# A change to a kernel

A Trainium2 kernel in raw Bass. Each change is traced through the code before it is run; then its result is given, and at the end why.

## The inputs

From the reference program:

~~~python
kernel_name = 'mk_xattn_ffn_d1_seqx_r8_773ff0'
~~~

The reference program's inputs, by name, type and shape:

~~~text
x: float32 [8, 128, 128]
ctx_1024: float32 [8, 128, 128]
L0_xattn_Wq: float32 [128, 128]
L0_xattn_bq: float32 [128]
L0_xattn_Wk: float32 [128, 128]
L0_xattn_bk: float32 [128]
L0_xattn_Wv: float32 [128, 128]
L0_xattn_bv: float32 [128]
L0_xattn_Wo: float32 [128, 128]
L0_xattn_bo: float32 [128]
L0_ffn_ln_gamma: float32 [128]
L0_ffn_ln_beta: float32 [128]
L0_ffn_gate_w: float32 [8, 128]
L0_ffn_w1: float32 [8, 256, 128]
L0_ffn_w2: float32 [8, 128, 256]
~~~

## The kernel

This version passes the check below. Parts that the changes do not touch are left out, as marked.

~~~python
from contextlib import ExitStack
import concourse.bass as bass
from concourse import mybir
F32 = mybir.dt.float32
F32R = mybir.dt.float32r
BF16 = mybir.dt.bfloat16
I32 = mybir.dt.int32
ALU = mybir.AluOpType
ACT = mybir.ActivationFunctionType
AX_X = mybir.AxisListType.X
P = 128
B, S, D = 8, 128, 128
H, DK = 16, 8
G = H // 2
E, F = 8, 256
FH = F // P
# ... lines 17 to 20 left out
VW = DK + 1
WIN = 128
# ... lines 23 to 30 stand in the diff
        def sem(name):
# ... lines 32 to 37 stand in the diff
        gate_sb = pk[:, 3 * D + 4:3 * D + 4 + E]
        pv = sb("pv", [P, 2 * D])
        wv_sb, wo_sb = pv[:, 0:D], pv[:, D:2 * D]
        rw = sb("rw", [P, 2 * D + E * E])
        bv_sb, bo_sb = rw[:, 0:D], rw[:, D:2 * D]
        low_sb = rw[:, 2 * D:2 * D + E * E]
        id_bf = sb("id_bf", [P, P], BF16)
        ones_mat = sb("ones_mat", [P, P])
        stats1 = sb("stats1", [P, B, 6])
        mv1 = sb("mv1", [P, B, 2])
# ... lines 48 to 60 stand in the diff
        v_st = [sb(f"v_st{u}", [P, VCOLS]) for u in range(2)]
        mx = [sb(f"mx{u}", [P, 2, G]) for u in range(2)]
        nm = [sb(f"nm{u}", [P, 2, 2, G], BF16) for u in range(2)]
        nm_T = [sb(f"nm_T{u}", [4 * G, S], BF16) for u in range(2)]
        prob = [sb(f"prob{h}", [P, 2, G // 2, S]) for h in range(2)]
        rden = sb("rden", [P, 2, H // 2])
        o_n = [sb(f"o_n{u}", [P, D]) for u in range(2)]
        o_T = [sb(f"o_T{u}", [P, S]) for u in range(2)]
# ... lines 69 to 72 left out
        xf_T = sb("xf_T", [P, B * S])
        stats3 = sb("stats3", [P, B, 6])
        mv3 = sb("mv3", [P, B, 2])
        rs3 = sb("rs3", [P, 2, B])
        xf_hi = sb("xf_hi", [P, B * S], F32R)
        xf_lo = sb("xf_lo", [P, B * S], F32R)
        gb = sb("gb", [P, 2, E])
        lg = sb("lg", [P, 4, B, E])
        lmax, lsum, lrec = sb("lmax", [P, B]), sb("lsum", [P, B]), sb("lrec", [P, B])
        pr = sb("pr", [P, B, E])
# ... lines 83 to 94 stand in the diff
        ps_o = [ps[:, 4 + h, :] for h in range(2)]
        ps_a, ps_b = ps[:, 6, :], ps[:, 7, :]
        ps_nm = ps_a[0:4 * G, 0:S // 2].bitcast(BF16)
        ps_xT = ps_b[:, 384:512]
# ... lines 99 to 104 stand in the diff
        in_kones = sem("in_kones")
        filled_c, filled_k, filled_q, filled_v, filled_1 = sem("filled_c"), sem("filled_k"), sem("filled_q"), sem("filled_v"), sem("filled_1")
        id_ready, warm_done = sem("id_ready"), sem("warm_done")
        st1_done, mv1_done, rstd1_done, xn_done = sem("st1_done"), sem("mv1_done"), sem("rstd1_done"), sem("xn_done")
        pool_step = sem("pool_step")
        xnT_done, xnT_sb = sem("xnT_done"), sem("xnT_sb")
        proj_done = [sem(f"proj{n}_done") for n in range(4)]
        hi_done = [sem(f"hi{n}_done") for n in range(4)]
        rest_done = [sem(f"rest{n}_done") for n in range(4)]
        mid_done = [sem(f"mid{n}_done") for n in range(4)]
        lo_done = [sem(f"lo{n}_done") for n in range(4)]
        stack_k = [sem(f"stack_k{h}") for h in range(2)]
        stack_q = [sem(f"stack_q{h}") for h in range(2)]
        vproj_done, v_done = sem("vproj_done"), sem("v_done")
        v_in = [sem(f"v_in{u}") for u in range(2)]
        kst_done, qst_done = sem("kst_done"), sem("qst_done")
        row_in = [sem(f"row_in{u}") for u in range(2)]
        s_done, max_done, nmh_done, nm_done, nmT_done, nmT_sb = (
            sem(n) for n in ("s_done", "max_done", "nmh_done", "nm_done", "nmT_done", "nmT_sb"))
        t_done, p_done, av_done, rden_done, on_done = (
            sem(n) for n in ("t_done", "p_done", "av_done", "rden_done", "on_done"))
        oT_done, oT_sb, op_done, x1_done, st2_done, mv2_done, rstd2_done, xf_done, st3_done = (
            sem(n) for n in ("oT_done", "oT_sb", "op_done", "x1_done", "st2_done", "mv2_done", "rstd2_done",
# ... lines 128 to 140 stand in the diff
            if not isinstance(n, int) or n > 0:
                eng.wait_ge(s, n)
        def both(t, c):
            return 2 * t + c
        def attention_steps(step):
            def run(eng):
                for c in range(2):
                    step(0, c, c)
                with eng.Fori(1, B // 2 - 1) as t:
                    for c in range(2):
                        step(t, c, 2 + c)
# ... lines 152 to 157 stand in the diff
            for h in range(2):
                a = slice(HALF * S * h, HALF * S * (h + 1))
                sp.dma_start(x_all[:, HALF * h:HALF * (h + 1), :], x_v[:, HALF * h:HALF * (h + 1), :])\
                    .then_inc(in_x[h], 16)
                if h == 0:
                    sp.dma_start(pk[:, :], pack_k).then_inc(in_pk, 16)
                sp.dma_start(ctx_T[:, a], ctxT[:, a]).then_inc(in_ctx[h], 16)
# ... lines 165 to 170 stand in the diff
                        if seg_part[s] == want:
                            sp.wait_ge(s_ready, 1)
                            sp.wait_ge(fill, 1 + h)
                            dst = res[s:P:DK, :, HALF * h:HALF * (h + 1), :].rearrange("p g b n -> p g (b n)")
                            src = part[:, want, HALF * S * h:HALF * S * (h + 1)]
                            sp.dma_start(dst, src).then_inc(done, 16)
            segments(k_part, k_res, K_SEG_PART, 0, hi_done[0], mid_done[0], lo_done[0], filled_k, stack_k[0])
            segments(q_part, q_res, Q_SEG_PART, 0, hi_done[1], mid_done[1], lo_done[1], filled_q, stack_q[0])
            def load_v(t, c):
                u = c % 2
                after(sp, av_done, 2 * both(t, c) - 2)
                sp.dma_start(v_st[u][:, :], v_res[:, both(t, c), :]).then_inc(v_in[u], 16)
            def rows(t, c):
                u = c % 2
                sp.wait_ge(nmT_sb, both(t, c) + 1)
# ... lines 186 to 219 stand in the diff
            steps = [0]
            def chained(ins, t=None):
                steps[0] += 1
                ins.then_inc(pool_step, 1)
                pool.wait_ge(pool_step, steps[0])
            for i, value in enumerate((EPS, -0.5, -1.0)):
                nc.gpsimd.memset(consts[:, i, :], value).then_inc(filled_c, 1)
            pool.wait_ge(filled_c, 3)
            nc.gpsimd.memset(q_res[:, :, 0:HALF, :].bitcast(I32), 0).then_inc(filled_q, 1)
            def inv_root(w, var, count):
                n = w.shape[2]
                count(nc.gpsimd.tensor_tensor(w[:, 0, :], var, consts[:, 0, 0:n], ALU.add))
                return nc.gpsimd.tensor_tensor(w[:, 1, :], w[:, 0, :], consts[:, 1, 0:n], ALU.pow)
            def half1(w, h):
                return w[:, :, HALF * h:HALF * (h + 1)]
            def root1(h):
                pool.wait_ge(mv1_done, HALF * (h + 1))
                inv_root(half1(rs1, h), mv1[:, HALF * h:HALF * (h + 1), 1], chained).then_inc(rstd1_done, 1)
            root1(0)
            nc.gpsimd.memset(v_res[:, 0:HALF, :], 1.0).then_inc(filled_v, 1)
            nc.gpsimd.memset(k_res[:, :, HALF:B, :].bitcast(I32), 0).then_inc(filled_k, 1)
            pool.wait_ge(filled_k, 2)
            for j in range(2):
                nc.gpsimd.dma_start(k_res[64 * j + 6:64 * j + 8, :, :, :], ones).then_inc(in_kones, 16)
            root1(1)
            nc.gpsimd.memset(q_res[:, :, HALF:B, :].bitcast(I32), 0).then_inc(filled_q, 1)
            nc.gpsimd.memset(v_res[:, HALF:B, :], 1.0).then_inc(filled_v, 1)
            nc.gpsimd.memset(ones_mat[:, :], 1.0).then_inc(filled_1, 1)
            pool.wait_ge(xn_done, B)
            pool.wait_ge(in_rw, 16)
# ... lines 250 to 255 stand in the diff
                u = c % 2
                b = both(t, c)
                pool.wait_ge(mv2_done, b + 1)
                k = [0]
                def count(ins):
                    k[0] += 1
                    ins.then_inc(pool_step, 1)
                    pool.wait_ge(pool_step, b * CHAIN2 + (base + k[0]))
                after(pool, xf_done, b - 1)
                count(inv_root(rs2[u], mv2[u][:, 1:2], count))
                count(nc.gpsimd.tensor_tensor(rs2[u][:, 2, :], mv2[u][:, 0:1], consts[:, 2, 0:1], ALU.mult))
                nc.gpsimd.tensor_tensor(rs2[u][:, 3, :], rs2[u][:, 2, :], rs2[u][:, 1, :], ALU.mult)\
                    .then_inc(rstd2_done, 1)
                assert k[0] == CHAIN2, k[0]
            def x_lo(t, c):
                b = both(t, c)
                pool.wait_ge(xT_sb, b + 1)
                nc.gpsimd.tensor_tensor(xf_lo[:, bass.ds(b * S, S)], xf_T[:, bass.ds(b * S, S)], xf_hi[:, bass.ds(b * S, S)],
# ... lines 274 to 290 stand in the diff
                act.wait_ge(proj_done[n], 1)
                nc.scalar.activation(part[:, 0, HALF * S * h:HALF * S * (h + 1)], ps[:, bank, :], ACT.Identity,
                                     bias=bias).then_inc(hi_done[n], 1)
            def mid_part(n, part, h):
                act.wait_ge(rest_done[n], 1)
                nc.scalar.activation(part[:, 1, HALF * S * h:HALF * S * (h + 1)], rest[:, n, :],
                                     ACT.Identity).then_inc(mid_done[n], 1)
            def xnT_copy(h):
                act.wait_ge(xnT_done, h + 1)
                nc.scalar.activation(xn_T[:, HALF * S * h:HALF * S * (h + 1)], ps[:, 1 + 4 * h, :],
                                     ACT.Identity).then_inc(xnT_sb, 1)
            act.wait_ge(filled_c, 1)
            nc.scalar.activation(warm[:, :], consts[:, 0, 0:1], ACT.Exp).then_inc(warm_done, 1)
# ... lines 304 to 320 left out
            def rows_out(t, c):
# ... lines 322 to 324 left out
                nc.scalar.activation(nm_T[c % 2][:, :], ps_nm, ACT.Identity).then_inc(nmT_sb, 1)
            def oT_copy(t, c):
                b = both(t, c)
                act.wait_ge(oT_done, b + 1)
                nc.scalar.activation(o_T[c % 2][:, :], ps_oT, ACT.Identity).then_inc(oT_sb, 1)
            def x_T(t, c):
                b = both(t, c)
                act.wait_ge(xT_done, b + 1)
                nc.scalar.activation(xf_hi[:, bass.ds(b * S, S)], ps_xT, ACT.Identity).then_inc(xhi_done, 1)
                nc.scalar.activation(xf_T[:, bass.ds(b * S, S)], ps_xT, ACT.Identity).then_inc(xT_sb, 1)
            def k_copy(t, c, h):
                after(act, t_done, 2 * (both(t, c) - 2) + h + 1)
# ... lines 337 to 342 stand in the diff
            k_copy(0, 0, 0)
            k_copy(0, 0, 1)
            mid_part(2, k_part, 1)
            xnT_copy(1)
            k_copy(0, 1, 0)
            k_copy(0, 1, 1)
            hi_part(3, 5, bq_sb, q_part, 1)
# ... lines 350 to 355 stand in the diff
                    mid_part(3, q_part, 1)
                if b + 2 < B:
# ... lines 358 to 369 left out
            attention_steps(step)(act)
            last = B // 2 - 1
# ... lines 372 to 394 stand in the diff
            def stats(h):
                dve.wait_ge(in_x[h], 16)
                for b in range(HALF * h, HALF * (h + 1)):
                    nc.vector.bn_stats(stats1[:, b, :], x_all[:, b, :]).then_inc(st1_done, 1)
                for b in range(HALF * h, HALF * (h + 1)):
                    dve.wait_ge(st1_done, b + 1)
                    nc.vector.bn_aggr(mv1[:, b, :], stats1[:, b, :]).then_inc(mv1_done, 1)
            def normal(h):
                dve.wait_ge(rstd1_done, h + 1)
                for b in range(HALF * h, HALF * (h + 1)):
                    nc.vector.tensor_scalar(xn[:, b, :], x_all[:, b, :], mv1[:, b, 0:1], rs1[:, 1, b:b + 1],
                                            ALU.subtract, ALU.mult).then_inc(xn_done, 1)
# ... lines 407 to 415 left out
            def values(h):
# ... lines 417 to 419 left out
                nc.vector.tensor_tensor(
# ... lines 421 to 423 left out
                    ALU.add).then_inc(v_done, 1)
# ... lines 425 to 433 left out
            nc.vector.tensor_copy(id_bf[:, :], id_sb).then_inc(id_ready, 1)
# ... lines 435 to 438 left out
            nc.vector.tensor_scalar(gb[:, 0, :], gate_sb, gam_sb, None, ALU.mult).then_inc(gb_done, 1)
            nc.vector.tensor_scalar(gb[:, 1, :], gate_sb, bet_sb, None, ALU.mult).then_inc(gb_done, 1)
# ... lines 441 to 450 left out
            def minus(t, c):
# ... lines 452 to 455 left out
                nc.vector.tensor_scalar(nm[u][:, :, 0, :], mx[u][:, :, :], -1.0, None, ALU.mult).then_inc(nmh_done, 1)
# ... lines 457 to 460 left out
            def norm(t, c):
# ... lines 462 to 465 left out
                nc.vector.reciprocal(rden[:, :, :], acc[:, :, :, DK]).then_inc(rden_done, 1)
                dve.wait_ge(rden_done, b + 1)
                nc.vector.tensor_tensor(
                    o_n[c % 2][:, :].rearrange("p (a h d) -> p a h d", a=2, d=DK), acc[:, :, :, 0:DK],
                    rden[:, :, :].rearrange("p a (h o) -> p a h o", o=1).broadcast_to([P, 2, H // 2, DK]), ALU.mult)\
                    .then_inc(on_done, 1)
            def residual(t, c):
# ... lines 473 to 477 left out
                nc.vector.tensor_tensor(x_all[:, b, :], ps_op, x_all[:, b, :], ALU.add).then_inc(x1_done, 1)
            def stats_x1(t, c):
# ... lines 480 to 483 left out
                nc.vector.bn_stats(stats2[u][:, :], x_all[:, b, :]).then_inc(st2_done, 1)
                dve.wait_ge(xb_done, 1)
                dve.wait_ge(st2_done, b + 1)
                nc.vector.bn_aggr(mv2[u][:, :], stats2[u][:, :]).then_inc(mv2_done, 1)
            def stats_xf(t, c):
                b = both(t, c)
# ... lines 490 to 503 stand in the diff
            maxima(0, 1, 0)
            maxima(0, 1, 1)
            minus(0, 1)
# ... lines 507 to 512 stand in the diff
                    q_copy(t, c + 2, 0)
                if b >= 1:
# ... lines 515 to 524 left out
                    stats_x1(t, c - 1)
                if b >= 2:
# ... lines 527 to 613 stand in the diff
                nc.tensor.matmul(ps[:, bank, :], w, src[:, HALF * S * h:HALF * S * (h + 1)],
                                 start=True, stop=True).then_inc(proj_done[n], 1)
            def turn(h):
                for b in range(HALF * h, HALF * (h + 1)):
                    pe.wait_ge(xn_done, b + 1)
                    i = b % HALF
                    last = nc.tensor.transpose(ps[:, 1 + 4 * h, 128 * i:128 * i + 128], xn[:, b, :], id_sb)
                last.then_inc(xnT_done, 1)
            def vproj(h):
                for b in range(HALF * h, HALF * (h + 1)):
                    i = b % HALF
                    last = nc.tensor.matmul(ps[:, 3 + 4 * h, 128 * i:128 * i + 128], ctx_T[:, S * b:S * b + S],
                                            wv_sb, start=True, stop=True)
                last.then_inc(vproj_done, 1)
# ... lines 628 to 643 left out
            def scores(t, c, h):
# ... lines 645 to 649 left out
                for i in range(4):
                    for j in range(2):
                        last = nc.tensor.matmul(ps_s[:, j, i, :], q_st[u][rows64(j), 4 * h + i, :],
                                                k_st[u][rows64(j), 4 * h + i, :], start=True, stop=True)
                last.then_inc(s_done, 1)
            def scores_T(t, c, h):
# ... lines 656 to 660 left out
                for i in range(4):
                    for j in range(2):
                        last = nc.tensor.matmul(ps_t[:, j, i, :], k_st[u][rows64(j), 4 * h + i, :],
                                                q_st[u][rows64(j), 4 * h + i, :], start=True, stop=True)
                last.then_inc(t_done, 1)
# ... lines 666 to 669 left out
            def products(t, c, h, at=None, between=None):
# ... lines 671 to 676 left out
                for i in range(8):
# ... lines 678 to 680 left out
                    last = nc.tensor.matmul(ps_o[h][:, VW * i:VW * i + WIN], prob[h][:, head % 2, head // 2 % 4, :],
                                            v_st[c % 2][:, VW * head:VW * head + WIN], start=True, stop=True)
                last.then_inc(av_done, 1)
            def out_T(t, c):
                b = both(t, c)
                pe.wait_ge(on_done, b + 1)
                after(pe, x1_done, b)
                nc.tensor.transpose(ps_oT, o_n[c % 2][:, :], id_sb).then_inc(oT_done, 1)
            def out_proj(t, c):
                pe.wait_ge(oT_sb, both(t, c) + 1)
                nc.tensor.matmul(ps_op, o_T[c % 2][:, :], wo_sb, start=True, stop=True).then_inc(op_done, 1)
            def turn_x(t, c, ahead):
# ... lines 693 to 698 stand in the diff
            scores(0, 1, 0)
# ... lines 700 to 705 stand in the diff
                else:
                    products(t, c - 1, 1, 2 if b + 1 < B else None, lambda: minus_T(t, c + 1))
# ... lines 708 to 716 left out
                        scores(t, c + 2, 1)
                products(t, c, 0, 4, between)
# ... lines 719 to 782 stand in the diff
    import concourse.bacc as bacc
    from concourse.bass_utils import run_bass_kernel_spmd as run
    a = {k: np.asarray(v) for k, v in inputs.items()}
    head_major = lambda w: w.reshape(w.shape[0], G, 2, DK).transpose(0, 2, 3, 1).reshape(w.shape[0], D)
    arrays = {
        "x": a["x"],
        "ctxT": a["ctx_1024"].reshape(B * S, D).T,
# ... lines 790 to 794 left out
        "row": np.concatenate([a["L0_xattn_bv"], a["L0_xattn_bo"],
                               np.tril(np.ones((E, E), np.float32), -1).reshape(-1)])[None, :],
        "w1T": a["L0_ffn_w1"].transpose(0, 2, 1),
        "w2T": a["L0_ffn_w2"].transpose(0, 2, 1).reshape(E, FH, P, D).transpose(0, 2, 1, 3),
        "ones": np.ones((2, B * G * S), np.float32).astype(ml_dtypes.bfloat16),
    }
    arrays = {k: np.ascontiguousarray(v) for k, v in arrays.items()}
# ... lines 802 to 808 stand in the diff
~~~

## The check

Each version is built for the chip and then run in the instruction-level simulator with its race detector on. The run must end, and the outputs must be finite and agree with the reference within bounds. A version can fail by a data race, a semaphore race, a deadlock, NaN or inf, wrong values, a read of memory that it has not written, or a refusal by the build. The simulator fills memory that was never written with NaN and refuses most reads of bytes that still belong to an earlier tile.

## Change 1, to the kernel above

~~~diff
--- before.py
+++ after.py
@@ -23,8 +23,10 @@
 VCOLS = H * VW + WIN - VW
 HALF = 4
 CH = 2
+CB = B // CH
+N = CB * S
 UNITS = E * CH
-def build(nc, x, ctxT, pack_k, pack_v, row, w1T, w2T, ones, out):
+def build(nc, x, ctxT, pack_k, pack_v, row, w1T, w2T, ones, comb_d, out):
     with ExitStack() as ctx:
         def sb(name, shape, dt=F32):
             return ctx.enter_context(nc.sbuf_tensor(name, shape, dt))
@@ -32,6 +34,14 @@
             return ctx.enter_context(nc.semaphore(name))
         x_all = sb("x_all", [P, B, D])
         ctx_T = sb("ctx_T", [P, B * S])
+        xn = sb("xn", [P, B, D])
+        xn_T = sb("xn_T", [P, B * S])
+        k_part = sb("k_part", [P, 3, B * S], BF16)
+        q_part = sb("q_part", [P, 3, B * S], BF16)
+        rest = sb("rest", [P, 4, HALF * S])
+        h_sb = [rest[:, FH * u:FH * (u + 1), :] for u in range(2)]
+        h_hi = [sb(f"h_hi{u}", [P, FH, N], F32R) for u in range(2)]
+        h_lo = [sb(f"h_lo{u}", [P, FH, N], F32R) for u in range(2)]
         pk = sb("pk", [P, 3 * D + 4 + E])
         wk_sb, wq_sb, id_sb = (pk[:, D * i:D * i + D] for i in range(3))
         bk_sb, bq_sb, gam_sb, bet_sb = (pk[:, 3 * D + i:3 * D + i + 1] for i in range(4))
@@ -48,13 +58,9 @@
         consts = sb("consts", [P, 3, B])
         warm = sb("warm", [P, 1])
         rs1 = sb("rs1", [P, 2, B])
-        xn = sb("xn", [P, B, D])
-        xn_T = sb("xn_T", [P, B * S])
-        k_part = sb("k_part", [P, 3, B * S], BF16)
-        q_part = sb("q_part", [P, 3, B * S], BF16)
-        rest = sb("rest", [P, 4, HALF * S])
         k_res = sb("k_res", [P, G, B, S], BF16)
         q_res = sb("q_res", [P, G, B, S], BF16)
+        cb = k_res[:, :, :, :].rearrange("p g b n -> p (g b n)").bitcast(F32).rearrange("p (e n) -> p e n", n=N)
         v_res = sb("v_res", [P, B, VCOLS])
         k_st = [sb(f"k_st{u}", [P, G, S], BF16) for u in range(2)]
         q_st = [sb(f"q_st{u}", [P, G, S], BF16) for u in range(2)]
@@ -83,12 +89,11 @@
         rk = sb("rk", [P, 2, B, E, E])
         rank = sb("rank", [P, B, E])
         comb = sb("comb", [P, B, E])
-        w1_raw = [sb(f"w1_raw{u}", [P, F]) for u in range(2)]
-        w1_hi = [sb(f"w1_hi{u}", [P, F], F32R) for u in range(2)]
-        w1_lo = [sb(f"w1_lo{u}", [P, F], F32R) for u in range(2)]
-        w2_sb = [sb(f"w2_sb{u}", [P, FH, D]) for u in range(2)]
-        h_sb = [sb(f"h_sb{u}", [P, FH, 512]) for u in range(2)]
-        cw = [sb(f"cw{u}", [P, B]) for u in range(2)]
+        comb_T = [sb(f"comb_T{ch}", [CB * E, S]) for ch in range(CH)]
+        w1_raw, w2_raw = sb("w1_raw", [P, E, F]), sb("w2_raw", [P, E, FH, D])
+        w1_hi, w1_lo = sb("w1_hi", [P, E, F], F32R), sb("w1_lo", [P, E, F], F32R)
+        w2_hi, w2_lo = sb("w2_hi", [P, E, FH, D], F32R), sb("w2_lo", [P, E, FH, D], F32R)
+        y_T = [sb(f"y_T{ch}", [P, N]) for ch in range(CH)]
         ps = ctx.enter_context(nc.psum_tensor("ps", [P, 8, 512], F32))
         ps_s = ps[:, 0:2, :].rearrange("p j (g n) -> p j g n", n=S)
         ps_t = ps[:, 2:4, :].rearrange("p j (g n) -> p j g n", n=S)
@@ -99,6 +104,8 @@
         ps_oT, ps_op = ps_b[:, 0:128], ps_b[:, 128:256]
         ps_lg = ps_a[:, 256:256 + B * E]
         ps_gs = ps_a[:, 384:384 + 2 * E]
+        ps_cT = ps_a[0:CB * E, 0:S]
+        ps_y = ps_b
         in_x = [sem(f"in_x{h}") for h in range(2)]
         in_ctx = [sem(f"in_ctx{h}") for h in range(2)]
         in_pk, in_pv, in_rw = sem("in_pk"), sem("in_pv"), sem("in_rw")
@@ -128,13 +135,15 @@
                              "xf_done", "st3_done"))
         xT_done, xT_sb, xhi_done, xlo_done, xb_done = sem("xT_done"), sem("xT_sb"), sem("xhi_done"), sem("xlo_done"), sem("xb_done")
         gb_done = sem("gb_done")
+        rank_done = sem("rank_done")
         mv3_done, rstd3_done, lg_mm, gate_step, lexp_done, comb_done = (
             sem(n) for n in ("mv3_done", "rstd3_done", "lg_mm", "gate_step", "lexp_done", "comb_done"))
-        w1_in = [sem(f"w1_in{u}") for u in range(2)]
-        w2_in = [sem(f"w2_in{u}") for u in range(2)]
-        w1h_done, w1l_done = sem("w1h_done"), sem("w1l_done")
-        f1_done, gelu_done, f2_done, cw_done, acc_done = (
-            sem(n) for n in ("f1_done", "gelu_done", "f2_done", "cw_done", "acc_done"))
+        w1_in, w2_in, wh_done, w1_done, w2_done = (sem(n) for n in ("w1_in", "w2_in", "wh_done", "w1_done", "w2_done"))
+        cT_done, cT_sb, comb_out = sem("cT_done"), sem("cT_sb"), sem("comb_out")
+        cb_in = sem("cb_in")
+        f1_done, gelu_done, hw_done, hhi_done, hlo_done, hlo_pool, f2_done, yT_sb, y_done, acc_done = (
+            sem(n) for n in ("f1_done", "gelu_done", "hw_done", "hhi_done", "hlo_done", "hlo_pool", "f2_done",
+                             "yT_sb", "y_done", "acc_done"))
         out_done = sem("out_done")
         block = ctx.enter_context(nc.Block())
         def after(eng, s, n):
@@ -152,6 +161,7 @@
                 for c in range(2):
                     step(B // 2 - 1, c, B - 2 + c)
             return run
+        GATE_STEPS, GATE_EXP = 14, 7
         @block.sync
         def _(sp):
             x_v = x.rearrange("b s d -> s b d")
@@ -165,6 +175,7 @@
                 if h == 0:
                     sp.dma_start(pv[:, :], pack_v).then_inc(in_pv, 16)
                     sp.dma_start(rw[:, :], row.broadcast_to([P, 2 * D + E * E])).then_inc(in_rw, 16)
+            sp.dma_start(w1_raw[:, :, :], w1T.rearrange("e c f -> c e f")).then_inc(w1_in, 16)
             def segments(part, res, seg_part, h, hi, rst, lo, fill, done):
                 for want, (s_ready) in ((0, hi), (1, rst), (2, lo)):
                     for s in range(SEGS):
@@ -186,34 +197,33 @@
                 for j in range(2):
                     sp.dma_start(q_st[u][64 * j + 6:64 * j + 8, :, :],
                                  nm_T[u][2 * G * j:2 * G * (j + 1), :]).then_inc(row_in[u], 16)
-            def weights_load(t, u):
-                e = 2 * t + u
-                after(sp, w1l_done, e - 1)
-                sp.dma_start(w1_raw[u][:, :], w1T[e, :, :]).then_inc(w1_in[u], 16)
-                after(sp, f2_done, CH * (e - 1))
-                sp.dma_start(w2_sb[u][:, :, :], w2T[e, :, :, :]).then_inc(w2_in[u], 16)
             sp.wait_ge(v_done, 1)
             load_v(0, 0)
             load_v(0, 1)
+            sp.dma_start(w2_raw[:, :, :, :].rearrange("p e f n -> p e (f n)"),
+                         w2T.rearrange("e p f n -> p e (f n)")).then_inc(w2_in, 16)
             segments(k_part, k_res, K_SEG_PART, 1, hi_done[2], mid_done[2], lo_done[2], filled_k, stack_k[1])
             rows(0, 0)
             rows(0, 1)
             segments(q_part, q_res, Q_SEG_PART, 1, hi_done[3], mid_done[3], lo_done[3], filled_q, stack_q[1])
             sp.wait_ge(v_done, 2)
-            for u in range(2):
-                weights_load(0, u)
             def step(t, c, b):
                 if 1 <= b < B - 1:
                     rows(t, c + 1)
                     load_v(t, c + 1)
             attention_steps(step)(sp)
-            with sp.Fori(1, E // 2) as t:
-                for u in range(2):
-                    weights_load(t, u)
+            for ch in range(CH):
+                sp.wait_ge(cT_sb, ch + 1)
+                sp.dma_start(comb_d[ch], comb_T[ch][:, :]).then_inc(comb_out, 16)
+                sp.wait_ge(comb_out, 16 * (ch + 1))
+                for e in range(E):
+                    after(sp, hw_done, E * (ch - 1) + e + 1)
+                    src = comb_d[ch].rearrange("(b e) n -> e b n", e=E)[e:e + 1].broadcast_to([P, CB, S])
+                    sp.dma_start(cb[:, e, :].rearrange("p (b n) -> p b n", n=S), src).then_inc(cb_in, 16)
             out_v = out.rearrange("b s d -> s b d")
             for ch in range(CH):
-                sp.wait_ge(acc_done, UNITS - CH + ch + 1)
-                sp.dma_start(out_v[:, 4 * ch:4 * ch + 4, :], x_all[:, 4 * ch:4 * ch + 4, :]).then_inc(out_done, 16)
+                sp.wait_ge(acc_done, ch + 1)
+                sp.dma_start(out_v[:, CB * ch:CB * (ch + 1), :], x_all[:, CB * ch:CB * (ch + 1), :]).then_inc(out_done, 16)
             sp.wait_ge(out_done, 16 * CH)
         @block.gpsimd
         def _(pool):
@@ -250,6 +260,20 @@
             nc.gpsimd.tensor_tensor(x_all[:, :, :], x_all[:, :, :],
                                     bo_sb.rearrange("p (o d) -> p o d", o=1).broadcast_to([P, B, D]),
                                     ALU.add).then_inc(xb_done, 1)
+            def split(hi, lo, raw, n, done):
+                nc.gpsimd.tensor_copy(hi, raw).then_inc(wh_done, 1)
+                pool.wait_ge(wh_done, n)
+                nc.gpsimd.tensor_tensor(lo, raw, hi, ALU.subtract).then_inc(done, 1)
+            def split1(e):
+                split(w1_hi[:, e, :], w1_lo[:, e, :], w1_raw[:, e, :], e + 1, w1_done)
+            def split2(e):
+                split(w2_hi[:, e, :, :], w2_lo[:, e, :, :], w2_raw[:, e, :, :], E + e + 1, w2_done)
+            pool.wait_ge(w1_in, 16)
+            for e in range(E):
+                split1(e)
+            pool.wait_ge(w2_in, 16)
+            for e in range(E // 2):
+                split2(e)
             base = steps[0]
             CHAIN2 = 3
             def root2(t, c):
@@ -274,17 +298,38 @@
                                         ALU.subtract).then_inc(xlo_done, 1)
             for c in range(2):
                 root2(0, c)
-            with pool.Fori(1, B // 2) as t:
+            with pool.Fori(1, B // 2 - 1) as t:
                 for c in range(2):
                     x_lo(t, c - 2)
                     root2(t, c)
-            x_lo(B // 2 - 1, 0)
+            last = B // 2 - 1
+            def root3(b0, b1):
+                pool.wait_ge(mv3_done, b1)
+                inv_root(rs3[:, :, b0:b1], mv3[:, b0:b1, 1], chained).then_inc(rstd3_done, 1)
+            steps[0] = base + (B - 2) * CHAIN2
+            root3(0, CB)
+            base += 1
+            x_lo(last, -2)
+            root2(last, 0)
+            x_lo(last, -1)
+            root2(last, 1)
             steps[0] = base + B * CHAIN2
-            pool.wait_ge(mv3_done, B - 1)
-            inv_root(rs3[:, :, 0:B - 1], mv3[:, 0:B - 1, 1], chained).then_inc(rstd3_done, 1)
-            pool.wait_ge(mv3_done, B)
-            inv_root(rs3[:, :, B - 1:B], mv3[:, B - 1:B, 1], chained).then_inc(rstd3_done, 1)
-            x_lo(B // 2 - 1, 1)
+            for e in range(E // 2, E):
+                split2(e)
+            x_lo(last, 0)
+            root3(CB, B - 1)
+            root3(B - 1, B)
+            x_lo(last, 1)
+            def low_pool(t, u):
+                k = 2 * t + u
+                pool.wait_ge(hhi_done, k + 1)
+                nc.gpsimd.tensor_tensor(h_lo[u][:, 1, :], h_sb[u][:, 1, :], h_hi[u][:, 1, :], ALU.subtract)\
+                    .then_inc(hlo_pool, 1)
+            for u in range(2):
+                low_pool(0, u)
+            with pool.Fori(1, UNITS // 2) as t:
+                for u in range(2):
+                    low_pool(t, u)
         @block.scalar
         def _(act):
             def hi_part(n, bank, bias, part, h):
@@ -337,6 +382,10 @@
                 a = slice(4 * h, 4 * h + 4)
                 nc.scalar.activation(k_st[c % 2][:, a, :], k_res[:, a, both(t, c), :], ACT.Identity)\
                     .then_inc(kst_done, 1)
+            def exp_gate(ch):
+                a = slice(CB * ch, CB * (ch + 1))
+                act.wait_ge(gate_step, GATE_STEPS * ch + GATE_EXP)
+                nc.scalar.activation(pr[:, a, :], lg[:, 0, a, :], ACT.Exp).then_inc(lexp_done, 1)
             hi_part(2, 4, bk_sb, k_part, 1)
             act.wait_ge(stack_k[0], 16 * SEGS)
             act.wait_ge(in_kones, 32)
@@ -350,6 +399,8 @@
             rows_out(0, 0)
             def step(t, c, b):
                 exps(t, c, 0)
+                if b == B - 1:
+                    exp_gate(0)
                 if b + 1 < B:
                     rows_out(t, c + 1)
                 if b == 0:
@@ -372,23 +423,40 @@
             second_norm(last, 0)
             x_T(last, 0)
             oT_copy(last, 1)
+            def gelu(t, u):
+                k = 2 * t + u
+                act.wait_ge(f1_done, k + 1)
+                after(act, hlo_done, k - 1)
+                after(act, hlo_pool, k - 1)
+                nc.scalar.activation(h_sb[u][:, :, :], ps[:, 2 * u:2 * u + 2, :], ACT.Gelu).then_inc(gelu_done, 1)
+            def high(t, u):
+                k = 2 * t + u
+                act.wait_ge(hw_done, k + 1)
+                after(act, f2_done, k - 1)
+                nc.scalar.activation(h_hi[u][:, :, :], h_sb[u][:, :, :], ACT.Identity).then_inc(hhi_done, 1)
+            gelu(0, 0)
+            gelu(0, 1)
             second_norm(last, 1)
             x_T(last, 1)
-            def gelu(t, n):
-                k = 4 * t + n
-                act.wait_ge(f1_done, k + 1)
-                after(act, f2_done, k - 1)
-                nc.scalar.activation(h_sb[n % 2][:, :, :], ps[:, 2 * (n % 2):2 * (n % 2) + 2, :], ACT.Gelu)\
-                    .then_inc(gelu_done, 1)
-            gelu(0, 0)
-            gelu(0, 1)
-            act.wait_ge(gate_step, 7)
-            nc.scalar.activation(pr[:, :, :], lg[:, 0, :, :], ACT.Exp).then_inc(lexp_done, 1)
-            gelu(0, 2)
-            gelu(0, 3)
-            with act.Fori(1, E // 2) as t:
-                for n in range(4):
-                    gelu(t, n)
+            high(0, 0)
+            for k in range(2, 4):
+                gelu(k // 2, k % 2)
+                high((k - 1) // 2, (k - 1) % 2)
+            exp_gate(1)
+            def out_copy(ch):
+                act.wait_ge(f2_done, E * (ch + 1))
+                nc.scalar.activation(y_T[ch][:, :], ps[:, 4 + ch, :], ACT.Identity).then_inc(yT_sb, 1)
+            def unit(t, u):
+                gelu(t, u)
+                high(t if u else t - 1, 1 - u)
+            for t0, t1 in ((2, E // 2 + 1), (E // 2 + 1, UNITS // 2)):
+                with act.Fori(t0, t1) as t:
+                    for u in range(2):
+                        unit(t, u)
+                if t1 < UNITS // 2:
+                    out_copy(0)
+            high(UNITS // 2 - 1, 1)
+            out_copy(1)
         @block.vector
         def _(dve):
             nc.vector.memset(k_res[:, :, 0:HALF, :].bitcast(I32), 0).then_inc(filled_k, 1)
@@ -490,14 +558,61 @@
                 dve.wait_ge(xb_done, 1)
                 dve.wait_ge(xf_done, b + 1)
                 nc.vector.bn_stats(stats3[:, b, :], xf[c % 2][:, :]).then_inc(st3_done, 1)
-            def weights_split(t, u):
-                e = 2 * t + u
-                dve.wait_ge(w1_in[u], 16 * (t + 1))
-                after(dve, f1_done, CH * (e - 1))
-                nc.vector.tensor_copy(w1_hi[u][:, :], w1_raw[u][:, :]).then_inc(w1h_done, 1)
-                dve.wait_ge(w1h_done, e + 1)
-                nc.vector.tensor_tensor(w1_lo[u][:, :], w1_raw[u][:, :], w1_hi[u][:, :], ALU.subtract)\
-                    .then_inc(w1l_done, 1)
+            def aggregate(b0, b1):
+                for b in range(b0, b1):
+                    dve.wait_ge(st3_done, b + 1)
+                    nc.vector.bn_aggr(mv3[:, b, :], stats3[:, b, :]).then_inc(mv3_done, 1)
+            steps = [0]
+            def chained(ins):
+                steps[0] += 1
+                ins.then_inc(gate_step, 1)
+                dve.wait_ge(gate_step, steps[0])
+            def over_e(a):
+                return a.rearrange("p (b o) -> p b o", o=1).broadcast_to([P, CB, E])
+            def over_b(a):
+                return a.rearrange("p (o e) -> p o e", o=1).broadcast_to([P, CB, E])
+            def gate_logits(ch):
+                a = slice(CB * ch, CB * (ch + 1))
+                dve.wait_ge(mv3_done, CB * (ch + 1))
+                dve.wait_ge(lg_mm, ch + 1)
+                chained(nc.vector.tensor_tensor(lg[:, 1, a, :], mv3[:, a, 0:1].broadcast_to([P, CB, E]),
+                                                over_b(ps_gs[:, 0:E]), ALU.mult))
+                chained(nc.vector.tensor_tensor(lg[:, 2, a, :], ps_lg.rearrange("p (b e) -> p b e", e=E)[:, a, :],
+                                                lg[:, 1, a, :], ALU.subtract))
+                dve.wait_ge(rstd3_done, 1 + 2 * ch)
+                chained(nc.vector.tensor_tensor(lg[:, 1, a, :], lg[:, 2, a, :], over_e(rs3[:, 1, a]), ALU.mult))
+                chained(nc.vector.tensor_tensor(lg[:, 2, a, :], lg[:, 1, a, :], over_b(ps_gs[:, E:2 * E]), ALU.add))
+                chained(nc.vector.tensor_reduce(lmax[:, a], lg[:, 2, a, :], AX_X, ALU.max))
+                chained(nc.vector.tensor_tensor(lg[:, 3, a, :], lg[:, 2, a, :], over_e(lmax[:, a]), ALU.subtract))
+                chained(nc.vector.tensor_copy(lg[:, 0, a, :], lg[:, 3, a, :]))
+                assert steps[0] == GATE_STEPS * ch + GATE_EXP
+            def gate_weights(ch):
+                a = slice(CB * ch, CB * (ch + 1))
+                dve.wait_ge(lexp_done, ch + 1)
+                chained(nc.vector.tensor_reduce(lsum[:, a], pr[:, a, :], AX_X, ALU.add))
+                chained(nc.vector.reciprocal(lrec[:, a], lsum[:, a]))
+                chained(nc.vector.tensor_tensor(lg[:, 1, a, :], pr[:, a, :], over_e(lrec[:, a]), ALU.mult))
+                prob_e = lg[:, 1, a, :]
+                mine = prob_e.rearrange("p b (e o) -> p b e o", o=1).broadcast_to([P, CB, E, E])
+                their = prob_e.rearrange("p b (o e) -> p b o e", o=1).broadcast_to([P, CB, E, E])
+                nc.vector.tensor_tensor(rk[:, 0, a, :, :], their, mine, ALU.is_gt).then_inc(gate_step, 1)
+                steps[0] += 1
+                chained(nc.vector.tensor_tensor(rk[:, 1, a, :, :], their, mine, ALU.is_equal))
+                low_b = low_sb.rearrange("p (o n) -> p o n", o=1).broadcast_to([P, CB, E * E])
+                eq = rk[:, 1, a, :, :].rearrange("p b a c -> p b (a c)")
+                gt = rk[:, 0, a, :, :].rearrange("p b a c -> p b (a c)")
+                chained(nc.vector.tensor_tensor(eq, eq, low_b, ALU.mult))
+                chained(nc.vector.tensor_tensor(gt, gt, eq, ALU.add))
+                nc.vector.tensor_reduce(rank[:, a, :], rk[:, 0, a, :, :], AX_X, ALU.add).then_inc(rank_done, 1)
+                dve.wait_ge(rank_done, ch + 1)
+                nc.vector.scalar_tensor_tensor(out=comb[:, a, :].rearrange("p b e -> p (b e)"),
+                                               in0=rank[:, a, :].rearrange("p b e -> p (b e)"), scalar=1.5,
+                                               in1=lg[:, 1, a, :].rearrange("p b e -> p (b e)"),
+                                               op0=ALU.is_lt, op1=ALU.mult).then_inc(comb_done, 1)
+                assert steps[0] == GATE_STEPS * (ch + 1)
+            def comb_out_copy(ch):
+                dve.wait_ge(cT_done, ch + 1)
+                nc.vector.tensor_copy(comb_T[ch][:, :], ps_cT).then_inc(cT_sb, 1)
             maxima(0, 0, 0)
             maxima(0, 0, 1)
             minus(0, 0)
@@ -507,6 +622,10 @@
             parts(3, 5, bq_sb, q_part, 1)
             values(1)
             def step(t, c, b):
+                if b == B - 2:
+                    aggregate(0, CB)
+                if b == B - 1:
+                    gate_logits(0)
                 if b + 2 < B:
                     if b == 1:
                         dve.wait_ge(stack_q[1], 16 * SEGS)
@@ -527,87 +646,53 @@
                     stats_xf(t, c - 2)
             attention_steps(step)(dve)
             last = B // 2 - 1
-            for u in range(2):
-                weights_split(0, u)
+            gate_weights(0)
             norm(last, 1)
+            comb_out_copy(0)
             stats_xf(last, 0)
-            for b in range(B - 1):
-                dve.wait_ge(st3_done, b + 1)
-                nc.vector.bn_aggr(mv3[:, b, :], stats3[:, b, :]).then_inc(mv3_done, 1)
+            aggregate(CB, B - 1)
             residual(last, 1)
             stats_x1(last, 1)
+            def weigh(t, u, ch):
+                k = 2 * t + u
+                dve.wait_ge(gelu_done, k + 1)
+                dve.wait_ge(cb_in, 16 * k + 16)
+                w = cb[:, bass.ds(k - E * ch, 1), :].broadcast_to([P, FH, N])
+                nc.vector.tensor_tensor(h_sb[u][:, :, :], h_sb[u][:, :, :], w, ALU.mult).then_inc(hw_done, 1)
+            def low(t, u):
+                k = 2 * t + u
+                dve.wait_ge(hhi_done, k + 1)
+                nc.vector.tensor_tensor(h_lo[u][:, 0, :], h_sb[u][:, 0, :], h_hi[u][:, 0, :], ALU.subtract)\
+                    .then_inc(hlo_done, 1)
+            def unit(t, u, ch):
+                weigh(t, u, ch)
+                low(t if u else t - 1, 1 - u)
+            weigh(0, 0, 0)
             stats_xf(last, 1)
-            dve.wait_ge(st3_done, B)
-            nc.vector.bn_aggr(mv3[:, B - 1, :], stats3[:, B - 1, :]).then_inc(mv3_done, 1)
-            steps = [0]
-            def chained(ins):
-                steps[0] += 1
-                ins.then_inc(gate_step, 1)
-                dve.wait_ge(gate_step, steps[0])
-            def over_e(a):
-                return a.rearrange("p (b o) -> p b o", o=1).broadcast_to([P, B, E])
-            def over_b(a):
-                return a.rearrange("p (o e) -> p o e", o=1).broadcast_to([P, B, E])
-            dve.wait_ge(mv3_done, B)
-            dve.wait_ge(lg_mm, 1)
-            chained(nc.vector.tensor_tensor(lg[:, 1, :, :], mv3[:, :, 0:1].broadcast_to([P, B, E]), over_b(ps_gs[:, 0:E]), ALU.mult))
-            chained(nc.vector.tensor_tensor(lg[:, 2, :, :], ps_lg.rearrange("p (b e) -> p b e", e=E),
-                                            lg[:, 1, :, :], ALU.subtract))
-            dve.wait_ge(rstd3_done, 2)
-            chained(nc.vector.tensor_tensor(lg[:, 1, :, :], lg[:, 2, :, :], over_e(rs3[:, 1, :]), ALU.mult))
-            chained(nc.vector.tensor_tensor(lg[:, 2, :, :], lg[:, 1, :, :], over_b(ps_gs[:, E:2 * E]), ALU.add))
-            chained(nc.vector.tensor_reduce(lmax[:, :], lg[:, 2, :, :], AX_X, ALU.max))
-            chained(nc.vector.tensor_tensor(lg[:, 3, :, :], lg[:, 2, :, :], over_e(lmax[:, :]), ALU.subtract))
-            chained(nc.vector.tensor_copy(lg[:, 0, :, :], lg[:, 3, :, :]))
-            dve.wait_ge(lexp_done, 1)
-            chained(nc.vector.tensor_reduce(lsum[:, :], pr[:, :, :], AX_X, ALU.add))
-            chained(nc.vector.reciprocal(lrec[:, :], lsum[:, :]))
-            chained(nc.vector.tensor_tensor(lg[:, 1, :, :], pr[:, :, :], over_e(lrec[:, :]), ALU.mult))
-            prob_e = lg[:, 1, :, :]
-            mine = prob_e.rearrange("p b (e o) -> p b e o", o=1).broadcast_to([P, B, E, E])
-            their = prob_e.rearrange("p b (o e) -> p b o e", o=1).broadcast_to([P, B, E, E])
-            nc.vector.tensor_tensor(rk[:, 0, :, :, :], their, mine, ALU.is_gt).then_inc(gate_step, 1)
-            nc.vector.tensor_tensor(rk[:, 1, :, :, :], their, mine, ALU.is_equal).then_inc(gate_step, 1)
-            steps[0] += 2
-            dve.wait_ge(gate_step, steps[0])
-            low_b = low_sb.rearrange("p (o n) -> p o n", o=1).broadcast_to([P, B, E * E])
-            eq = rk[:, 1, :, :, :].rearrange("p b a c -> p b (a c)")
-            gt = rk[:, 0, :, :, :].rearrange("p b a c -> p b (a c)")
-            chained(nc.vector.tensor_tensor(eq, eq, low_b, ALU.mult))
-            chained(nc.vector.tensor_tensor(gt, gt, eq, ALU.add))
-            chained(nc.vector.tensor_reduce(rank[:, :, :], rk[:, 0, :, :, :], AX_X, ALU.add))
-            nc.vector.scalar_tensor_tensor(out=comb[:, :, :].rearrange("p b e -> p (b e)"),
-                                           in0=rank[:, :, :].rearrange("p b e -> p (b e)"), scalar=1.5,
-                                           in1=lg[:, 1, :, :].rearrange("p b e -> p (b e)"),
-                                           op0=ALU.is_lt, op1=ALU.mult).then_inc(comb_done, 1)
-            dve.wait_ge(comb_done, 1)
-            def weigh(t, u):
-                e = 2 * t + u
-                after(dve, acc_done, CH * (e - 1))
-                nc.vector.tensor_copy(cw[u][:, :], comb[:, :, e]).then_inc(cw_done, 1)
-                dve.wait_ge(cw_done, e + 1)
-            def accumulate(t, n):
-                k = 4 * t + n
-                u, ch = n // 2, n % 2
-                dve.wait_ge(f2_done, k + 1)
-                after(dve, acc_done, k - 1)
-                for i in range(4):
-                    tile = 4 * ch + i
-                    last = nc.vector.scalar_tensor_tensor(
-                        out=x_all[:, tile, :], in0=ps[:, 4 + n % 2, 128 * i:128 * i + 128],
-                        scalar=cw[u][:, tile:tile + 1], in1=x_all[:, tile, :], op0=ALU.mult, op1=ALU.add)
-                last.then_inc(acc_done, 1)
-            def experts(t, more):
-                for n in range(4):
-                    if n % 2 == 0:
-                        weigh(t, n // 2)
-                    accumulate(t, n)
-                    if n % 2 == 0 and more:
-                        weights_split(t + 1, n // 2)
-            experts(0, True)
-            with dve.Fori(1, E // 2 - 1) as t:
-                experts(t, True)
-            experts(E // 2 - 1, False)
+            aggregate(B - 1, B)
+            weigh(0, 1, 0)
+            low(0, 0)
+            gate_logits(1)
+            unit(1, 0, 0)
+            unit(1, 1, 0)
+            gate_weights(1)
+            with dve.Fori(2, E // 2) as t:
+                for u in range(2):
+                    unit(t, u, 0)
+            comb_out_copy(1)
+            unit(E // 2, 0, 1)
+            unit(E // 2, 1, 1)
+            def add_out(ch):
+                dve.wait_ge(y_done, ch + 1)
+                a = slice(CB * ch, CB * (ch + 1))
+                nc.vector.tensor_tensor(x_all[:, a, :], ps_y.rearrange("p (b d) -> p b d", d=D), x_all[:, a, :],
+                                        ALU.add).then_inc(acc_done, 1)
+            add_out(0)
+            with dve.Fori(E // 2 + 1, UNITS // 2) as t:
+                for u in range(2):
+                    unit(t, u, 1)
+            low(UNITS // 2 - 1, 1)
+            add_out(1)
         @block.tensor
         def _(pe):
             def proj(n, bank, w, src, h):
@@ -693,6 +778,21 @@
                 pe.wait_ge(xf_done, both(t, c) + 1)
                 pe.wait_ge(x1_done, both(t, c) + ahead)
                 nc.tensor.transpose(ps_xT, xf[c % 2][:, :], id_sb).then_inc(xT_done, 1)
+            def gate_products(b0, b1):
+                if b0 == 0:
+                    pe.wait_ge(nmT_sb, B)
+                    pe.wait_ge(filled_1, 1)
+                    pe.wait_ge(gb_done, 2)
+                    nc.tensor.matmul(ps_gs, ones_mat[:, :], gb[:, :, :], start=True, stop=True)
+                for b in range(b0, b1):
+                    pe.wait_ge(xT_sb, b + 1)
+                    last = nc.tensor.matmul(ps_lg[:, E * b:E * b + E], xf_T[:, S * b:S * b + S], gb[:, 0, :],
+                                            start=True, stop=True)
+                return last
+            def comb_turn(ch):
+                pe.wait_ge(comb_done, ch + 1)
+                nc.tensor.transpose(ps_cT, comb[:, CB * ch:CB * (ch + 1), :].rearrange("p b e -> p (b e)"), id_sb)\
+                    .then_inc(cT_done, 1)
             scores(0, 0, 0)
             scores(0, 0, 1)
             pe.wait_ge(id_ready, 1)
@@ -700,6 +800,8 @@
             minus_T(0, 0)
             scores(0, 1, 1)
             def step(t, c, b):
+                if b == B - 1:
+                    gate_products(0, CB).then_inc(lg_mm, 1)
                 scores_T(t, c, 0)
                 if b == 0:
                     minus_T(t, c + 1)
@@ -719,64 +821,64 @@
                 if b >= 2:
                     turn_x(t, c - 2, 2)
             attention_steps(step)(pe)
-            def first(t, n):
-                k = 4 * t + n
-                u, ch = (n // 2) % 2, n % 2
-                e = 2 * t + n // 2
-                pe.wait_ge(w1l_done, e + 1)
+            def first(k):
+                ch, e = divmod(k, E)
+                pe.wait_ge(w1_done, e + 1)
                 after(pe, gelu_done, k - 1)
-                a = slice(512 * ch, 512 * ch + 512)
+                a = slice(N * ch, N * (ch + 1))
                 for fh in range(FH):
                     w = slice(P * fh, P * fh + P)
                     for i, (l, r) in enumerate(((w1_lo, xf_hi), (w1_hi, xf_lo), (w1_hi, xf_hi))):
-                        last = nc.tensor.matmul(ps[:, 2 * (n % 2) + fh, :], l[u][:, w], r[:, a],
+                        last = nc.tensor.matmul(ps[:, 2 * (k % 2) + fh, :], l[:, e, w], r[:, a],
                                                 start=(i == 0), stop=(i == 2))
                 last.then_inc(f1_done, 1)
-            def second(t, n):
-                k = 4 * t + n
-                u = n // 2
-                pe.wait_ge(gelu_done, k + 1)
-                if n % 2 == 0:
-                    pe.wait_ge(w2_in[u], 16 * (t + 1))
-                after(pe, acc_done, k - 1)
-                for i in range(4):
-                    for fh in range(FH):
-                        last = nc.tensor.matmul(ps[:, 4 + n % 2, 128 * i:128 * i + 128],
-                                                h_sb[n % 2][:, fh, 128 * i:128 * i + 128], w2_sb[u][:, fh, :],
-                                                start=(fh == 0), stop=(fh == FH - 1))
+            def second(k):
+                ch, e = divmod(k, E)
+                u = k % 2
+                pe.wait_ge(w2_done, e + 1)
+                pe.wait_ge(hlo_done, k + 1)
+                pe.wait_ge(hlo_pool, k + 1)
+                for fh in range(FH):
+                    for i, (l, r) in enumerate(((w2_hi, h_hi), (w2_lo, h_hi), (w2_hi, h_lo))):
+                        last = nc.tensor.matmul(ps[:, 4 + ch, :], l[:, e, fh, :], r[u][:, fh, :],
+                                                start=(e == 0 and fh == 0 and i == 0),
+                                                stop=(e == E - 1 and fh == FH - 1 and i == 2))
                 last.then_inc(f2_done, 1)
+            def out_turn(ch):
+                pe.wait_ge(yT_sb, ch + 1)
+                after(pe, acc_done, ch)
+                for i in range(CB):
+                    last = nc.tensor.transpose(ps_y[:, D * i:D * i + D], y_T[ch][:, S * i:S * i + S], id_sb)
+                last.then_inc(y_done, 1)
             last = B // 2 - 1
-            def logits(b):
-                pe.wait_ge(xT_sb, b + 1)
-                return nc.tensor.matmul(ps_lg[:, E * b:E * b + E], xf_T[:, S * b:S * b + S], gb[:, 0, :],
-                                        start=True, stop=True)
             products(last, 1, 1)
             turn_x(last, 0, 1)
+            comb_turn(0)
             pe.wait_ge(max_done, 2 * B)
-            pe.wait_ge(xlo_done, B // CH)
-            first(0, 0)
+            pe.wait_ge(xlo_done, CB)
+            first(0)
             pe.wait_ge(xT_sb, B - 1)
             out_T(last, 1)
-            pe.wait_ge(filled_1, 1)
-            pe.wait_ge(gb_done, 2)
-            nc.tensor.matmul(ps_gs, ones_mat[:, :], gb[:, :, :], start=True, stop=True)
+            pe.wait_ge(cT_sb, 1)
+            gate_products(CB, B - 1)
             out_proj(last, 1)
-            for b in range(B - 1):
-                logits(b)
+            first(1)
+            first(2)
             turn_x(last, 1, 1)
-            logits(B - 1).then_inc(lg_mm, 1)
-            pe.wait_ge(xlo_done, B)
-            for n in range(4):
-                first(0, n + 1)
-                second(0, n)
-            with pe.Fori(1, E // 2 - 1) as t:
-                for n in range(4):
-                    first(t, n + 1)
-                    second(t, n)
-            for n in range(4):
-                if n < 3:
-                    first(E // 2 - 1, n + 1)
-                second(E // 2 - 1, n)
+            gate_products(B - 1, B).then_inc(lg_mm, 1)
+            pe.wait_ge(on_done, B)
+            pe.wait_ge(xT_sb, B)
+            for k in range(UNITS):
+                second(k)
+                if k == 4:
+                    comb_turn(1)
+                if k + 3 == E:
+                    pe.wait_ge(xlo_done, B)
+                if k + 3 < UNITS:
+                    first(k + 3)
+                if k == E:
+                    out_turn(0)
+            out_turn(1)
 def kernel(**inputs):
     import ml_dtypes
     import numpy as np
@@ -802,7 +904,8 @@
     nc = bacc.Bacc("TRN2", target_bir_lowering=False, num_devices=1)
     args = {k: nc.dram_tensor(f"in_{k}", v.shape, mybir.dt.from_np(v.dtype), kind="ExternalInput").ap()
             for k, v in arrays.items()}
+    comb_d = nc.dram_tensor("comb_T_dram", (CH, CB * E, S), F32, kind="Internal").ap()
     out = nc.dram_tensor("out", (B, S, D), F32, kind="ExternalOutput").ap()
-    build(nc, out=out, **args)
+    build(nc, comb_d=comb_d, out=out, **args)
     r = run(nc, [{f"in_{k}": v for k, v in arrays.items()}], core_ids=[0])
     return r.results[0]["out"]
~~~

### Trace

1. Hunks in order.
- Constants CB=4, N=512; `comb_d` argument.
- SBUF: `h_sb` becomes views of `rest`; `h_hi`/`h_lo` are new; `cb` is a view of `k_res`; whole-E weight tensors, `comb_T` and `y_T` are new.
- PSUM: `ps_cT` in bank 6, `ps_y` = bank 7.
- Semaphores: `rank_done`, single `w1_in`/`w2_in`, `wh_done`, `cT_*`, `comb_out`, `cb_in`, `hw_done`, `hhi_done`, `hlo_*`, `yT_sb`, `y_done`.
- SP: one load each for w1 and w2, comb store, E broadcast loads per half, output.
- Pool: weight splits, `root3` placed early, `low_pool`.
- Act: `exp_gate`, `gelu`, `high`, `out_copy`.
- DVE: gate in two halves, `weigh`, `low`, `add_out`.
- PE: `gate_products`, `comb_turn`, `first`/`second`/`out_turn`.
- Host: an internal DRAM tensor.

2. Sizes. `k_res` holds 8·8·128·2 = 16384 B per partition; `cb` needs 8·512·4 = 16384 B. `rest` has 4·512 floats, and each `h_sb[u]` takes two rows of 512. The six weight tensors take 8 KiB each, 48 KiB in all; `h_hi`/`h_lo` take 16 KiB. The printed large tensors come to roughly 175 KiB, well below 208 KiB.

3. Does the `cb` load overwrite `k_res` while `k_copy` still reads it? SP waits `cT_sb >= 1`. DVE issues `comb_out_copy(0)` after `norm(last, 1)`, whose products follow the last scores, which need the last `k_st`. The last `k_res` read is therefore complete before that.

4. `rest` against `h_sb`: the last reads of `rest` are DVE's in `parts(3, ...)`, after Act's `mid_part(3, ...)` at an early step. The `lo` segments and scores of later batches depend on it and on the DVE `parts`. The first `gelu` is many waited steps later.

5. Pool step counts. `root3(0, CB)` sets `steps[0] = base + 18`, chains one to base+19, then `base += 1`. `root2` for b=6 waits 18 + (base+1+k), beginning at old base+20. The count agrees. `mv3_done` 4 comes from `aggregate(0, CB)` at DVE step 6; `stats_xf` for b=3 ran in step 5. No cycle there.

6. Gate half 0. PE `gate_products(0, CB)` at b=7 waits `nmT_sb` 8, which Act's `rows_out` produced in step 6. DVE `gate_logits(0)` then raises `gate_step` to 7, Act's `exp_gate(0)` gives `lexp_done` 1, and `gate_weights(0)` reaches 14. `comb_done` 1 releases `comb_turn(0)`, and `cT_sb` 1 releases `gate_products(CB, B - 1)`. Bank 6 accesses alternate under waits: PE writes logits, DVE reads under `lg_mm`, PE transposes after `comb_done`, DVE copies under `cT_done`, PE writes after `cT_sb`.

7. Startup of the expert pipeline. `first(0)` uses banks 0,1 after `max_done` 16. `first(1)` uses banks 2,3 after `out_T(last, 1)`, which waited `on_done` 8, so the exps that read `ps_t` are over. `first(2)` waits `gelu_done` 1. `second(0)` waits `hlo_done` 1 and `hlo_pool` 1; DVE reaches `low(0, 0)` after `weigh(0, 1, 0)`, which needs `gelu_done` 2, given by `first(1)`. This moves on. Bank 4 is free by `pe.wait_ge(on_done, B)`.

8. Middle: k=4 on PE runs `comb_turn(1)`, needing `comb_done` 2. DVE gets there after `unit(1,1,0)` (k=3), which needs `first(3)`, issued after `second(0)`. `exp_gate(1)` follows `high` of k=2 on Act, which needs `hw_done` 3 from `unit(1,0,0)`. No cycle. DVE then does k=4..7 and `comb_out_copy(1)`. `unit(E // 2, 0, 1)` waits for cb load 8, which SP issues after `cT_sb` 2 and `hw_done` 1.

9. The output path: Act `out_copy(0)` waits `f2_done` 8 after its k=9 unit; PE's `second(8)` then `first(11)`, then `out_turn(0)` waits `yT_sb` 1. `first(9)` was issued at k=6, so Act can finish that unit: `high` of k=8 needs `hw_done` 9, and DVE's `weigh` for k=8 precedes `add_out(0)`. DVE waits `y_done` 1 after `unit(E // 2, 1, 1)`; that is k=9 plus `low` for k=8. It closes without a cycle.

10. The `comb_d` round trip: the store increments `comb_out`, and SP waits `16 * (ch + 1)` before reading. One store is in flight at a time, so that wait is met by a full set.

11. The broadcast loads. For ch=0 the guard is `after(sp, hw_done, E * (ch - 1) + e + 1)`. With e = 0..7 the number is -7..0, and `after` emits a wait only for n > 0. So eight DMAs go out back to back, each `.then_inc(cb_in, 16)` on one semaphore. DVE waits `dve.wait_ge(cb_in, 16 * k + 16)`: 16 for k=0, 32 for k=1. Is 16 reachable only when load 0 has landed? The DMA engines page of the Trainium skill says a DMA's 16 counts come from engines that finish independently, completion is not FIFO per issuing engine, and two DMAs in flight on one semaphore let a wait for the earlier pass on the later one's increments. Load 0 with 15 counts and load 1 with 1 meets the wait.

12. Does anything else order it? `weigh` for k=0 has only `gelu_done` 1 besides; `gelu` does not depend on SP's `cb` loads. No line waits for `cb_in` at 128 first. In half 1, load e waits `hw_done` e+1, but those counts reach 8 before `comb_out_copy(1)`, so all eight again go out together; k=8 waits 144 with 256 possible.

13. Compare the other shared DMA semaphores: `in_kones` is waited at 32, its total; `stack_k` at 16·SEGS; `v_in[u]` has one semaphore per slot; `w1_in` and `w2_in` carry one DMA each now. Only `cb_in` is waited at a partial value with later increments in flight.

14. Weighing. Sizes, counts, banks and cycles close. The fault is `cb_in`: a wait for 16·(k+1) that different DMAs' increments can meet, from the very first `weigh`. The same hole lets DVE read `cb` too early, but the ambiguous wait itself is met first, since `weigh` waits before it reads, and by the constants no guard holds the eight loads back. The forecast is a semaphore race.

Verdict before the run: it fails with a semaphore race (chance of passing: 12 in 100).

### Result

The version failed with a semaphore race.

~~~text
SemaphoreRace: DVE (I-1178) waits for semaphore $195 cb_in >= 16, which can be met by SP (I-201) (incremented it to 16) and also by SP (I-207) (incremented it to 112): on hardware the wait may pass after either.
~~~

## Trying a fix

Steps 11 to 13 found it. The wait is the first `weigh`, `cb_in >= 16`; I-201 is the load that brings `cb_in` to 16, and I-207 brings it to 112 = 7·16, so a load six places later was already in flight on one semaphore.

~~~diff
--- before.py
+++ after.py
@@ -141,5 +141,5 @@
         w1_in, w2_in, wh_done, w1_done, w2_done = (sem(n) for n in ("w1_in", "w2_in", "wh_done", "w1_done", "w2_done"))
         cT_done, cT_sb, comb_out = sem("cT_done"), sem("cT_sb"), sem("comb_out")
-        cb_in = sem("cb_in")
+        cb_in = [sem(f"cb_in{u}") for u in range(2)]
         f1_done, gelu_done, hw_done, hhi_done, hlo_done, hlo_pool, f2_done, yT_sb, y_done, acc_done = (
             sem(n) for n in ("f1_done", "gelu_done", "hw_done", "hhi_done", "hlo_done", "hlo_pool", "f2_done",
@@ -218,7 +218,7 @@
                 sp.wait_ge(comb_out, 16 * (ch + 1))
                 for e in range(E):
-                    after(sp, hw_done, E * (ch - 1) + e + 1)
+                    after(sp, hw_done, E * ch + e - 1)
                     src = comb_d[ch].rearrange("(b e) n -> e b n", e=E)[e:e + 1].broadcast_to([P, CB, S])
-                    sp.dma_start(cb[:, e, :].rearrange("p (b n) -> p b n", n=S), src).then_inc(cb_in, 16)
+                    sp.dma_start(cb[:, e, :].rearrange("p (b n) -> p b n", n=S), src).then_inc(cb_in[e % 2], 16)
             out_v = out.rearrange("b s d -> s b d")
             for ch in range(CH):
@@ -657,5 +657,5 @@
                 k = 2 * t + u
                 dve.wait_ge(gelu_done, k + 1)
-                dve.wait_ge(cb_in, 16 * k + 16)
+                dve.wait_ge(cb_in[u], 16 * t + 16)
                 w = cb[:, bass.ds(k - E * ch, 1), :].broadcast_to([P, FH, N])
                 nc.vector.tensor_tensor(h_sb[u][:, :, :], h_sb[u][:, :, :], w, ALU.mult).then_inc(hw_done, 1)
~~~

Load k now follows `hw_done` k-1, hence the wait of `weigh` k-2, the previous load on its semaphore. For k = 2t+u, t+1 loads give 16·t+16. In half 1 the guard E+e-1 also exceeds the e+1 needed to overwrite `cb`. SP waits only for weighings whose loads were issued, so no cycle appears. One more semaphore is needed. A later fault hidden by the first is the main risk. Chance of passing: 85 in 100.

The patched version passed the check.

The pass confirms the cause, the counts and the absence of a cycle in the simulator; the patched version was not run on a chip. The patch cures the fault. It gives up the eight loads in flight together: at most two now are. One semaphore for each expert would keep that overlap, but `weigh` inside `dve.Fori` would then need its semaphore chosen by a loop value, so those loops would have to be unrolled or their waits put before them.

## Why change 1 failed

The rule is the one in the message, and the Trainium skill's DMA page gives its reason: a DMA's counts come from engines that finish independently. A DMA's increment that a wait for another DMA's does not count is safe only when it is ordered after the wait or after the increments that the wait counted.

Before the change there was no `cb` load. The weight loads had a semaphore for each slot, `w1_in[u]`, and `after(sp, w1l_done, e - 1)` held the reload until DVE had passed the wait for the load before it in that slot.

A chip could be harmed (not run): `weigh` might multiply by old `k_res` bytes still in `cb`. The same page reports stale reads of this kind on trn2.

The trace in hindsight. The forecast was right, and by the true cause. Steps 11 and 12 decided it: the guard values -7 to 0, the wait of 16, and the finding that `gelu_done` does not order the loads.

Step 2 holds as an estimate: the printed tensors of 2 KiB or more per partition add up to about 176 KiB, near its "roughly 175 KiB". With the small ones the printed tensors come to about 189 KiB, still below 208 KiB.

Step 13's "Only `cb_in` is waited at a partial value" rests partly on left-out lines, since the waits on `row_in` and `v_in` are not printed. The pass of the patched version, which changes no other semaphore, supports it for the checker. That pass also settles, for the simulator, the doubts about cycles, counts and banks in the parts that the patch leaves alone.

To carry over. When a change sends several DMAs to one semaphore and the consumer waits at partial counts, evaluate the producer's guard for each group of trips: guards that are zero, negative or already met when the loads are issued, as in half 1, hold none of them back. Each partial wait needs the next DMA on that semaphore held until the wait has passed or the earlier DMA is complete, or a semaphore of its own.
